# A change to a kernel

A Trainium2 kernel in raw Bass. Each change is traced through the code before it is run; then its result is given, and at the end why.

## The inputs

From the reference program:

~~~python
kernel_name = 'mk_conv_preact_d2_conv_nchw256_r2_8e9379'
~~~

The reference program's inputs, by name, type and shape:

~~~text
x: float32 [16, 128, 32, 32]
L0_conv_router_w: float32 [8, 256]
L0_conv_fused_w: float32 [1024, 16, 3, 3]
L0_conv_shared_w: float32 [128, 16, 1, 1]
L0_conv_gn_shared_g: float32 [128]
L0_conv_gn_shared_b: float32 [128]
L0_conv_expert_g: float32 [8, 128]
L0_conv_expert_b: float32 [8, 128]
L1_conv_qkv_w: float32 [384, 128]
L1_conv_qkv_b: float32 [384]
L1_conv_proj_w: float32 [128, 128]
L1_conv_proj_b: float32 [128]
L1_conv_cpb_w1: float32 [128, 2]
L1_conv_cpb_b1: float32 [128]
L1_conv_cpb_w2: float32 [8, 128]
L1_conv_dw_w: float32 [128, 1, 7, 7]
~~~

## The kernel

This version passes the check below. Parts that the changes do not touch are left out, as marked.

~~~python
from contextlib import ExitStack
import concourse.bass as bass
from concourse import mybir
F32 = mybir.dt.float32
F16 = mybir.dt.float16
BF16 = mybir.dt.bfloat16
I32 = mybir.dt.int32
U32 = mybir.dt.uint32
ALU = mybir.AluOpType
ACT = mybir.ActivationFunctionType
AX = mybir.AxisListType
B, C, H, W = 16, 128, 32, 32
PIX = H * W
HALF = PIX // 2
E = 8
TOP = 2
QD = 32
Q = C // QD
HEADS, HD = 8, 16
WS = 8
TOK = WS * WS
ROWS = H // WS
WROW = PIX // ROWS
PAIRS = (PIX // TOK) // 2
PAD = 3
HP = H + 2 * PAD
DWK = 7
HANK = 64
SLOT = B * HP
EPS = 1e-5
BN = float(1.0 / (1.0 + 1e-5) ** 0.5)
REL = 2 * WS - 1
GC = C // E
SH = 2 * 3 * GC
WPAD = W + 2
RUN = H * WPAD + W
WQ, WK, WV, WP, WSH = (C * n for n in range(5))
RWM = 5 * C
RWS = RWM + E
CW2 = RWS + E
EXG = CW2 + HEADS
EXB = EXG + E
VEC = EXB + E
SHG, SHB, BQ, BK, BV, BP = range(VEC, VEC + 6)
WCOLS = VEC + 6
AV4, AV16, OM = 0, C, 2 * C
PM = 2 * C + QD
CCOLS = PM + 2
ID, ID2, SEL, EYE, ONE, TBL = 0, C, 2 * C, 2 * C + 4 * C, 2 * C + 4 * C + B, 2 * C + 4 * C + B + C
TABLE = WS * REL * WS
TCOLS = TBL + TABLE
G_CONV, G_QKV, G_IMAGE = 6, 8, 16
SM_SETUP, SM_IMAGE = 4, PAIRS + 2
P_QK = 3
P_Y = 3
P_X = 7
SEMS = """
w_loaded x_loaded0 x_loaded1 x_loaded2 x_loaded3
setup_dve setup_act setup_pe setup_pool
xin_loaded xn_saved rows_loaded xn_done chosen chosen_w g_ready
y_copied bn_done aggr_done squares_done sums_done sm_ready setup_read group_read group_square group_var
rstd_done coef_scale coef_shift coefs_done silu_done sum_shared sum_first xr_done
xw_done xr_saved x1_loaded q_hi k_hi q_lo k_lo q_saved k_split k_saved stacked0 stacked1
v_done v_turned vt_done vp_done s_ready s_max mx_done c_hi c_lo ct_done st_ready exp_done pv_done
recip_done o_done acc_done acc_saved vt_clear
tap_zero tap_loaded0 tap_loaded1 tap_loaded2 tap_loaded3 dw_ready dw_copied pe_turned acc_loaded out_done stored settled_sp settled_pool settled_dve
""".split()
def program(nc, x, wa, wx, dw, l1, cst, tmp, out):
    with ExitStack() as ctx:
        def sb(name, shape, dt=F32):
            return ctx.enter_context(nc.sbuf_tensor(name, shape, dt))
        def bank(name):
            return ctx.enter_context(nc.psum_tensor(name, [C, 512], F32))
# ... lines 74 to 83 left out
        xw = sb("xw", [C, PIX])
# ... lines 85 to 98 left out
        cc = sb("cc", [C, CCOLS])
# ... lines 100 to 108 left out
        mv = sb("mv", [C, 3, 2])
# ... lines 110 to 132 left out
        hb = o[:, 0:TABLE]
        free = [y[:, n, :] for n in range(3)] + [xin[:, :], xr[:, :], x1[:, :], xw[:, :], o[:, :]]
        free += [t[:, :, :].rearrange("p t n -> p (t n)").bitcast(F32) for t in (qhl, khl)]
        free.append(pt[:, :, :, :, :].rearrange("p s w i n -> p (s w i n)"))
        free.append(xn[:, :, :].rearrange("p h w -> p (h w)")[:, 0:PIX])
        for t in (kpar[:, :, :, :, :].rearrange("p t w a m -> p (t w a m)").bitcast(F32),
                  vp[:, :, :, :].rearrange("p w i c -> p (w i c)")):
            free += [t[:, 0:PIX], t[:, PIX:2 * PIX]]
        acc = free[0:B]
        g = [bank("g0"), bank("g1")]
        sbk = [bank("s0"), bank("s1")]
        tbk = [bank("t0"), bank("t1")]
        pvb = bank("pv")
        sm = bank("sm")
        smb = sm[:, :].bitcast(BF16)
        xs = nc.dram_tensor("xs", [C, (H + 2) * WPAD], F32).ap()
        sq_d = nc.dram_tensor("sq_d", [2, C, PIX], F16).ap()
        sk_d = nc.dram_tensor("sk_d", [2, C, 2 * PIX], F16).ap()
        acc_d = nc.dram_tensor("acc_d", [B, C, PIX], F32).ap()
        sem = {n: ctx.enter_context(nc.semaphore(n)) for n in SEMS}
        tap_loaded = [sem[f"tap_loaded{n}"] for n in range(4)]
        stacked = [sem["stacked0"], sem["stacked1"]]
        x_loaded = [sem[f"x_loaded{n}"] for n in range(4)]
        def use_base(b):
            last = isinstance(b, int) and b == B - 1
            return 2 * G_CONV + G_QKV + G_IMAGE * b - (G_CONV if last else 0)
        def conv_use(j):
            if isinstance(j, int) and j < 2:
                return (G_CONV + G_QKV) * j
            return use_base(j - 2)
        def qkv_use(j):
            if isinstance(j, int) and j == 0:
                return G_CONV
            last = isinstance(j, int) and j == B - 1
            return use_base(j - 1) + (0 if last else G_CONV)
        def proj_use(b):
            if isinstance(b, int) and b >= B - 2:
                return use_base(b) + (G_QKV if b == B - 2 else 0)
            return use_base(b) + G_CONV + G_QKV
        LAST_USE = proj_use(B - 1) + 2
        def small_slots(b):
            names = [f"max{p}" for p in range(PAIRS)]
            if not (isinstance(b, int) and b >= B - 2):
                names.insert(P_Y, "gn_y")
                names.insert(P_X + 1, "gn_x")
            return {n: k for k, n in enumerate(names)}
        def sm_use(b, name):
            before = SM_IMAGE * b - (2 if isinstance(b, int) and b == B - 1 else 0)
            return SM_SETUP + 5 + small_slots(b)[name] + before
        def images(eng, step):
            step(0, True, True, True)
            with eng.Fori(1, B - 3) as b:
                step(b, True, True, True)
            step(B - 3, True, True, False)
            step(B - 2, True, False, False)
            step(B - 1, False, False, False)
        block = ctx.enter_context(nc.Block())
        @block.sync
        def _(sp):
            xb = x.rearrange("b c h w -> c b (h w)")
            sp.dma_start(w[:, :], wa).then_inc(sem["w_loaded"], 16)
            sp.dma_start(cc[:, :], cst).then_inc(sem["w_loaded"], 16)
            sp.dma_start(tc[:, 0:TCOLS], tmp).then_inc(sem["w_loaded"], 16)
            sp.dma_start(l1s[:, :], l1).then_inc(sem["w_loaded"], 16)
            for n in range(4):
                sp.dma_start(xall[:, 4 * n:4 * n + 4, :], xb[:, 4 * n:4 * n + 4, :]).then_inc(x_loaded[n], 16)
            def load_x(j):
                if not (isinstance(j, int) and j == 0):
                    sp.wait_ge(sem["sum_shared"], j)
                    sp.sem_inc(sem["settled_sp"], 1)
                src = x[j] if isinstance(j, int) else x[bass.ds(j, 1)]
                src = src.rearrange("c h w -> c (h w)") if isinstance(j, int) else src.rearrange("b c h w -> c (b h w)")
                sp.dma_start(xin[:, :], src).then_inc(sem["xin_loaded"], 16)
            def save_xn(j):
                sp.wait_ge(sem["xn_done"], j + 1)
                sp.sem_inc(sem["settled_sp"], 1)
                if not (isinstance(j, int) and j == 0):
                    sp.wait_ge(sem["rows_loaded"], 32 * TOP * j)
                    sp.sem_inc(sem["settled_sp"], 1)
                sp.dma_start(xs, xn[:, :, :].rearrange("p h w -> p (h w)")).then_inc(sem["xn_saved"], 16)
            def save_qk(j):
                sp.wait_ge(sem["q_lo"], 2 * j + 2)
                sp.sem_inc(sem["settled_sp"], 1)
                if not (isinstance(j, int) and j == 0):
                    sp.wait_ge(sem["stacked1"], 96 * j)
                    sp.sem_inc(sem["settled_sp"], 1)
                sp.dma_start(sq_d.rearrange("t c n -> c t n"), qhl[:, :, :]).then_inc(sem["q_saved"], 16)
                sp.wait_ge(sem["k_split"], j + 1)
                sp.sem_inc(sem["settled_sp"], 1)
                sp.dma_start(sk_d.rearrange("t c n -> c t n"),
                             kpar[:, :, :, :, :].rearrange("p t w a m -> p t (w a m)")).then_inc(sem["k_saved"], 16)
            def stack_qk(j, half):
# ... lines 225 to 230 left out
                    sp.wait_ge(sem["st_ready"], PAIRS * (j - 1) + PAIRS // 2 * (half + 1))
                    sp.sem_inc(sem["settled_sp"], 1)
                n, m = HALF * half, 2 * HALF * half
                for part, t in enumerate((0, 1, 0)):
                    sp.dma_start(qs[QD * part:QD * part + QD, :, n:n + HALF],
                                 sq_d[t, :, n:n + HALF].rearrange("(i c) n -> c i n", i=Q)).then_inc(stacked[half], 16)
                for part, t in enumerate((0, 0, 1)):
                    sp.dma_start(ks[QD * part:QD * part + QD, :, m:m + 2 * HALF],
                                 sk_d[t, :, m:m + 2 * HALF].rearrange("(i c) n -> c i n", i=Q)).then_inc(stacked[half], 16)
            def image_acc(b):
                return acc_d[b] if isinstance(b, int) else acc_d[bass.ds(b, 1)].rearrange("b c n -> c (b n)")
            def save_xr(j):
                sp.wait_ge(sem["xr_done"], j + 1)
                sp.sem_inc(sem["settled_sp"], 1)
                sp.dma_start(image_acc(j), xr[:, :]).then_inc(sem["xr_saved"], 16)
            def load_x1(b):
                sp.wait_ge(sem["acc_saved"], 16 * b)
                sp.sem_inc(sem["settled_sp"], 1)
                sp.wait_ge(sem["xr_saved"], 16 * b + 16)
                sp.sem_inc(sem["settled_sp"], 1)
                sp.dma_start(x1[:, :], image_acc(b)).then_inc(sem["x1_loaded"], 16)
            def save_acc(b):
                sp.wait_ge(sem["acc_done"], 2 * b + 2)
                sp.sem_inc(sem["settled_sp"], 1)
                sp.dma_start(image_acc(b), x1[:, :]).then_inc(sem["acc_saved"], 16)
            def step(b, has1, has2, has3):
                load_x1(b)
                if has1:
                    save_qk(b + 1)
                    stack_qk(b + 1, 0)
                if has3:
                    load_x(b + 3)
                    save_xn(b + 3)
                if has2:
                    save_xr(b + 2)
                if has1:
                    stack_qk(b + 1, 1)
                save_acc(b)
# ... lines 269 to 280 left out
            def load_taps(c, s):
                for q in range(Q):
                    at = (QD * q + c) * DWK * HANK
                    sp.dma_start(taps[QD * q:QD * q + QD, s, :, QD * q:QD * q + QD],
                                 bass.AP(dw.tensor, at, [[1, QD], [HANK, DWK], [1, QD]])).then_inc(tap_loaded[s], 16)
# ... lines 286 to 295 left out
        def _(pool):
# ... lines 297 to 309 left out
            def choose(j):
# ... lines 311 to 313 left out
                else:
                    pool.wait_ge(sem["g_ready"], conv_use(j - 1) + G_CONV)
                    pool.wait_ge(sem["coefs_done"], j)
                pool.sem_inc(sem["settled_pool"], 1)
# ... lines 318 to 326 left out
            def load_rows(j):
                pool.wait_ge(sem["xn_saved"], 16 * j + 16)
                pool.sem_inc(sem["settled_pool"], 1)
                for k in range(TOP):
                    e = pool.value_load(rnum[0:1, bass.ds(4 * j + 2 + k, 1)], min_val=0, max_val=E - 1)
                    size = (H + 2) * WPAD
                    for s in range(2):
                        src = bass.AP(xs.tensor, e * (GC * size) + s * WPAD, [[1, 3], [size, GC], [1, RUN]])
                        dst = xsh[SH // 2 * s:SH // 2 * (s + 1), k, :, :].rearrange("p h w -> p (h w)")[:, 0:RUN]
                        pool.dma_start(dst, src).then_inc(sem["rows_loaded"], 16)
            def rsqrt(j, n, count):
                pool.wait_ge(sem["group_var"], 2 * j + n + 1)
                nc.gpsimd.tensor_tensor(rstd[:, 0:count], var[:, 0:count], power[:, 0, 0:count],
                                        ALU.pow).then_inc(sem["rstd_done"], 1)
            def step(b, has1, has2, has3):
                pool.wait_ge(sem["v_turned"], b + 1)
                pool.sem_inc(sem["settled_pool"], 1)
                src = vtmp[:, :].rearrange("p (c y) -> p c y", c=QD)
                dst = vt[:, :].rearrange("p (c s) -> p c s", c=QD)[:, :, bass.ds(b * HP + PAD, H)]
                nc.gpsimd.tensor_copy(dst, src).then_inc(sem["vt_done"], 1)
                if has2:
                    rsqrt(b + 2, 0, 3)
                if has3:
                    choose(b + 3)
                if has2:
                    rsqrt(b + 2, 1, 1)
                if has3:
                    load_rows(b + 3)
# ... lines 355 to 366 left out
            pool.wait_ge(sem["st_ready"], B * PAIRS)
            pool.memset(stack[:, 0:4 * DWK * C], 0.0).then_inc(sem["tap_zero"], 1)
        @block.scalar
        def _(act):
# ... lines 371 to 373 left out
            act.wait_ge(sem["setup_pe"], 2)
            act.activation(xw[:, 0:512], tbk[1][:, :], ACT.Sigmoid, scale=BN).then_inc(sem["setup_act"], 1)
            for n in range(2):
                act.wait_ge(sem["setup_dve"], (14, 19)[n])
                act.activation(rs[:, 8:16], rs[:, 0:8], ACT.Exp, bias=rs[:, 16:17],
                               accum_out=rs[:, 17:18]).then_inc(sem["setup_act"], 1)
            def normalise(j):
                act.wait_ge(sem["xin_loaded"], 16 * j + 16)
                if isinstance(j, int) and j == 0:
                    act.wait_ge(sem["setup_dve"], 9)
                    act.wait_ge(sem["setup_pool"], 1)
                    sc, sh = gn0[:, 0, 0:1], gn0[:, 1, 0:1]
                else:
                    act.wait_ge(sem["xn_saved"], 16 * j)
                    act.wait_ge(sem["g_ready"], conv_use(j - 1) + G_CONV)
                    sc, sh = gn0[:, 0, bass.ds(j, 1)], gn0[:, 1, bass.ds(j, 1)]
                act.activation(xn[:, 1:H + 1, 1:W + 1], xin[:, :].rearrange("p (y x) -> p y x", x=W), ACT.Identity, bias=sh, scale=sc).then_inc(sem["xn_done"], 1)
            def copy_y(j, k):
                u = conv_use(j)
                if k == 0:
                    if isinstance(j, int) and j == 0:
                        act.wait_ge(sem["setup_dve"], 33)
                    else:
                        act.wait_ge(sem["xr_done"], j)
                for h in range(2):
                    act.wait_ge(sem["g_ready"], u + 2 * k + h + 1)
                    act.activation(y[:, k, h * HALF:(h + 1) * HALF], g[h][:, :],
                                   ACT.Identity).then_inc(sem["y_copied"], 1)
            def silu(j):
                act.wait_ge(sem["coefs_done"], j + 1)
                for k in range(3):
                    act.activation(y[:, k, :], y[:, k, :], ACT.Silu, bias=coef[:, 1, k:k + 1],
                                   scale=coef[:, 0, k:k + 1]).then_inc(sem["silu_done"], 1)
            def window(j):
                act.wait_ge(sem["coef_shift"], 2 * j + 2)
                if not (isinstance(j, int) and j == 0):
                    act.wait_ge(sem["g_ready"], qkv_use(j - 1) + G_QKV)
                else:
                    act.wait_ge(sem["setup_dve"], 33)
                src = xr[:, :].rearrange("p (wy r wx c) -> p wy r wx c", wy=ROWS, r=WS, wx=ROWS)
                dst = xw[:, :].rearrange("p (wy wx r c) -> p wy r wx c", wy=ROWS, r=WS, wx=ROWS)
                for wy in range(ROWS):
                    last = act.activation(dst[:, wy], src[:, wy], ACT.Identity, bias=coef2[:, 1:2],
                                          scale=coef2[:, 0:1])
                last.then_inc(sem["xw_done"], 1)
            def v_out(b):
                u = qkv_use(b)
                act.wait_ge(sem["v_turned"], b)
                for h in range(2):
                    act.wait_ge(sem["g_ready"], u + 4 + h + 1)
                    act.activation(vn[:, h * HALF:(h + 1) * HALF], g[h][:, :], ACT.Identity,
                                   bias=w[:, BV:BV + 1]).then_inc(sem["v_done"], 1)
                act.wait_ge(sem["pv_done"], PAIRS * b)
                for h in range(2):
                    act.wait_ge(sem["g_ready"], u + 6 + h + 1)
                    for par in range(2):
                        rows = slice(TOK * par, TOK * par + TOK)
                        act.activation(vp[rows, PAIRS * h:PAIRS * (h + 1), :, HD * par:HD * par + HD],
                                       g[h][rows, :].rearrange("p (w i c) -> p w i c", w=PAIRS, i=Q),
                                       ACT.Identity).then_inc(sem["vp_done"], 1)
            def exponential(b, p):
                s = PAIRS * b + p
                act.wait_ge(sem["st_ready"], s + 1)
                act.wait_ge(sem["pv_done"], PAIRS * b + max(p - 1, 0))
                act.activation(pt[:, p % 2].rearrange("p w i n -> p (w i n)"), tbk[p % 2][:, :],
                               ACT.Exp).then_inc(sem["exp_done"], 1)
            def step(b, has1, has2, has3):
                if has2:
                    copy_y(b + 2, 0)
                for p in range(PAIRS):
                    if has2 and p == P_Y + 1:
                        silu(b + 2)
                    if has3 and p == P_X:
                        normalise(b + 3)
                    exponential(b, p)
                    if has2 and p < TOP:
                        copy_y(b + 2, p + 1)
                if has1:
                    v_out(b + 1)
                if has2:
                    window(b + 2)
            normalise(0)
            for k in range(3):
                copy_y(0, k)
            silu(0)
            normalise(1)
            window(0)
            v_out(0)
            for k in range(3):
                copy_y(1, k)
            silu(1)
            normalise(2)
            window(1)
            images(act, step)
            act.wait_ge(sem["acc_saved"], 16 * B)
            for c in range(QD):
                if c % 2 == 0:
                    act.dma_start(acc[c // 2], acc_d[c // 2]).then_inc(sem["acc_loaded"], 16)
                act.wait_ge(sem["dw_ready"], c + 1)
                src = (sbk + tbk)[c % 4]
                act.activation(vt[:, c * SLOT:c * SLOT + 512], src[:, :], ACT.Identity).then_inc(sem["dw_copied"], 1)
        @block.vector
        def _(dve):
            v = nc.vector
            step_no = [0]
            def link(ins):
                step_no[0] += 1
                ins.then_inc(sem["setup_dve"], 1)
                dve.wait_ge(sem["setup_dve"], step_no[0])
# ... lines 483 to 497 left out
            dve.wait_ge(sem["sm_ready"], 1)
            v.tensor_copy(sgs[:, :, :].rearrange("p b t -> p (b t)"), sm[:, 0:2 * B]).then_inc(sem["setup_read"], 1)
            dve.wait_ge(sem["setup_read"], 1)
            v.tensor_tensor(sva[:, :], sgs[:, :, 0], sgs[:, :, 0], ALU.mult).then_inc(sem["group_square"], 1)
# ... lines 502 to 511 left out
            dve.wait_ge(sem["sm_ready"], 2)
            v.tensor_copy(rs[:, 0:8], sm[0:B, 0:E]).then_inc(sem["setup_read"], 1)
            dve.wait_ge(sem["setup_read"], 2)
            link(v.tensor_copy(rs[:, 40:48], rs[:, 0:8]))
# ... lines 516 to 533 left out
            dve.wait_ge(sem["sm_ready"], 3)
            v.tensor_copy(route[:, :, :].rearrange("p b t -> p (b t)"), sm[:, 0:4 * B]).then_inc(sem["setup_read"], 1)
            dve.wait_ge(sem["setup_read"], 3)
            link(v.tensor_copy(identb[:, :], tc[:, ID:ID + C]))
# ... lines 538 to 541 left out
            dst = bias[:, :].rearrange("p (h m) -> p h m", h=HEADS)
            link(v.tensor_scalar(dst, src, 16.0, None, ALU.mult))
            link(v.scalar_tensor_tensor(out=dst[TOK:C], in0=src[TOK:C], scalar=16.0, in1=dst[TOK:C],
                                        op0=ALU.mult, op1=ALU.subtract))
            dve.wait_ge(sem["sm_ready"], 4)
            v.tensor_tensor(btot[:, :], sm[:, 0:1], w[:, BP:BP + 1], ALU.add).then_inc(sem["setup_read"], 1)
            dve.wait_ge(sem["setup_read"], 4)
            link(v.tensor_scalar(w[:, BQ:BQ + 1], w[:, BQ:BQ + 1], HD ** -0.5, None, ALU.mult))
            def group_sums(j, n, count):
                v.tensor_tensor(sq[:, 0:count], mv[:, 0:count, 0], mv[:, 0:count, 0],
                                ALU.mult).then_inc(sem["squares_done"], 1)
                dve.wait_ge(sem["squares_done"], 2 * j + n + 1)
                v.tensor_tensor(mv[:, 0:count, 1], mv[:, 0:count, 1], sq[:, 0:count],
                                ALU.add).then_inc(sem["sums_done"], 1)
            def group_variance(j, n, count, use):
                dve.wait_ge(sem["sm_ready"], use)
                v.tensor_copy(gs[:, 0:count, :].rearrange("p k t -> p (k t)"),
                              sm[:, 0:2 * count]).then_inc(sem["group_read"], 1)
                dve.wait_ge(sem["group_read"], 2 * j + n + 1)
                v.tensor_tensor(sq[:, 0:count], gs[:, 0:count, 0], gs[:, 0:count, 0],
                                ALU.mult).then_inc(sem["group_square"], 1)
                dve.wait_ge(sem["group_square"], 2 * j + n + 2)
                v.scalar_tensor_tensor(out=var[:, 0:count], in0=gs[:, 0:count, 1], scalar=EPS,
                                       in1=sq[:, 0:count], op0=ALU.add,
                                       op1=ALU.subtract).then_inc(sem["group_var"], 1)
            def y_stats(j, k):
                for h in range(2):
                    dve.wait_ge(sem["y_copied"], 6 * j + 2 * k + h + 1)
                    last = v.bn_stats(st[:, 2 * k + h, :], y[:, k, h * HALF:(h + 1) * HALF])
                if k == 2:
                    last.then_inc(sem["bn_done"], 1)
                    dve.wait_ge(sem["bn_done"], 2 * j + 1)
                    dve.sem_inc(sem["settled_dve"], 1)
                    for k in range(3):
                        last = v.bn_aggr(mv[:, k, :], st[:, 2 * k:2 * k + 2, :].rearrange("p a s -> p (a s)"))
                    last.then_inc(sem["aggr_done"], 1)
                    dve.wait_ge(sem["aggr_done"], 2 * j + 1)
                    group_sums(j, 0, 3)
            def y_coefs(j):
                dve.wait_ge(sem["rstd_done"], 2 * j + 1)
                dve.wait_ge(sem["chosen"], j + 1)
                if not (isinstance(j, int) and j == 0):
                    dve.wait_ge(sem["silu_done"], 3 * j)
                v.tensor_tensor(coef[:, 0, :], rstd[:, :], gb[:, 0, :], ALU.mult).then_inc(sem["coef_scale"], 1)
                dve.wait_ge(sem["coef_scale"], 2 * j + 1)
                v.tensor_tensor(shift[:, :], gs[:, :, 0], coef[:, 0, :], ALU.mult).then_inc(sem["coef_shift"], 1)
                dve.wait_ge(sem["coef_shift"], 2 * j + 1)
                v.tensor_tensor(coef[:, 1, :], gb[:, 1, :], shift[:, :], ALU.subtract).then_inc(sem["coefs_done"], 1)
            def residual(j, part):
                wk = [(route[:, j, k:k + 1] if isinstance(j, int)
                       else route[:, :, :].rearrange("p b t -> p (b t)")[:, bass.ds(4 * j + k, 1)]) for k in range(TOP)]
                if part == 0:
                    dve.wait_ge(sem["silu_done"], 3 * j + 1)
                    if not (isinstance(j, int) and j == 0):
                        dve.wait_ge(sem["xr_saved"], 16 * j)
                        dve.wait_ge(sem["xw_done"], j)
                    v.tensor_tensor(xr[:, :], y[:, 0, :], xin[:, :], ALU.add).then_inc(sem["sum_shared"], 1)
                    return
                if part == 1:
                    dve.wait_ge(sem["silu_done"], 3 * j + 2)
                    dve.wait_ge(sem["sum_shared"], j + 1)
                    v.scalar_tensor_tensor(out=xr[:, :], in0=y[:, 1, :], scalar=wk[0], in1=xr[:, :],
                                           op0=ALU.mult, op1=ALU.add).then_inc(sem["sum_first"], 1)
                    return
                dve.wait_ge(sem["silu_done"], 3 * j + 3)
                dve.wait_ge(sem["sum_first"], j + 1)
                v.scalar_tensor_tensor(out=xr[:, :], in0=y[:, 2, :], scalar=wk[1], in1=xr[:, :],
                                       op0=ALU.mult, op1=ALU.add).then_inc(sem["xr_done"], 1)
                dve.wait_ge(sem["xr_done"], j + 1)
                for h in range(2):
                    last = v.bn_stats(st[:, h, :], xr[:, h * HALF:(h + 1) * HALF])
                last.then_inc(sem["bn_done"], 1)
                dve.wait_ge(sem["bn_done"], 2 * j + 2)
                dve.sem_inc(sem["settled_dve"], 1)
                v.bn_aggr(mv[:, 0, :], st[:, 0:2, :].rearrange("p a s -> p (a s)")).then_inc(sem["aggr_done"], 1)
                dve.wait_ge(sem["aggr_done"], 2 * j + 2)
                group_sums(j, 1, 1)
            def x_coefs(j):
                dve.wait_ge(sem["rstd_done"], 2 * j + 2)
                v.tensor_copy(coef2[:, 0:1], rstd[:, 0:1]).then_inc(sem["coef_scale"], 1)
                v.scalar_tensor_tensor(out=coef2[:, 1:2], in0=gs[:, 0, 0:1], scalar=-1.0, in1=rstd[:, 0:1],
                                       op0=ALU.mult, op1=ALU.mult).then_inc(sem["coef_shift"], 1)
            def maxima(b, p):
                s = PAIRS * b + p
                dve.wait_ge(sem["s_ready"], s + 1)
                v.tensor_reduce(mx[:, :], sbk[p % 2][:, :].rearrange("p (h m) -> p h m", h=HEADS), AX.X,
                                ALU.max).then_inc(sem["s_max"], 1)
                dve.wait_ge(sem["s_max"], s + 1)
                v.tensor_copy(cm[:, 0:HEADS], mx[:, :]).then_inc(sem["c_hi"], 1)
                dve.wait_ge(sem["c_hi"], s + 1)
                v.tensor_tensor(cm[:, HEADS:2 * HEADS], mx[:, :], cm[:, 0:HEADS], ALU.subtract).then_inc(sem["c_lo"], 1)
            def outputs(b, r):
                n = ROWS * b + r
                dve.wait_ge(sem["pv_done"], PAIRS * b + 2 * r + 2)
                v.reciprocal(rec[:, :], pvb[:, WROW:2 * WROW]).then_inc(sem["recip_done"], 1)
                dve.wait_ge(sem["recip_done"], n + 1)
                if r == 0 and not (isinstance(b, int) and b == 0):
                    dve.wait_ge(sem["acc_done"], 2 * b)
                v.tensor_tensor(o[:, r * WROW:(r + 1) * WROW].rearrange("p (r x c) -> p x r c", r=WS, x=ROWS),
                                pvb[:, 0:WROW].rearrange("p (x r c) -> p x r c", r=WS, x=ROWS),
                                rec[:, :].rearrange("p (x r c) -> p x r c", r=WS, x=ROWS),
                                ALU.mult).then_inc(sem["o_done"], 1)
            def split_qk(b, n):
                dst, col, used, each, hi, lo = ((qhl, BQ, "q_saved", 16, "q_hi", "q_lo"),
                                                (khl, BK, "k_split", 1, "k_hi", "k_lo"))[n]
                dve.wait_ge(sem[used], each * b)
                for h in range(2):
                    part = slice(h * HALF, (h + 1) * HALF)
                    dve.wait_ge(sem["g_ready"], qkv_use(b) + 2 * n + h + 1)
                    v.tensor_scalar(dst[:, 0, part], g[h][:, :], w[:, col:col + 1], None,
                                    ALU.add).then_inc(sem[hi], 1)
                for h in range(2):
                    part = slice(h * HALF, (h + 1) * HALF)
                    dve.wait_ge(sem[hi], 2 * b + h + 1)
                    v.scalar_tensor_tensor(out=dst[:, 1, part], in0=g[h][:, :], scalar=w[:, col:col + 1],
                                           in1=dst[:, 0, part], op0=ALU.add, op1=ALU.subtract
                                           ).then_inc(sem[lo], 1)
            def part_k(b):
                dve.wait_ge(sem["k_lo"], 2 * b + 2)
                dve.wait_ge(sem["k_saved"], 16 * b)
                for t in range(2):
                    for par in range(2):
                        last = v.tensor_scalar(kpar[:, t, :, par, :], khl[:, t, :].rearrange("p (w m) -> p w m", m=TOK),
                                               cc[:, PM + par:PM + par + 1], None, ALU.mult)
                last.then_inc(sem["k_split"], 1)
            def turn_v(b):
                dve.wait_ge(sem["v_done"], 2 * b + 2)
                dve.wait_ge(sem["vt_done"], b)
                v.transpose(vtmp[:, :].rearrange("p (c y) -> p y c", c=QD),
                            vn[:, :].rearrange("p (y x) -> p y x", x=W)[:, :, ::-1]).then_inc(sem["v_turned"], 1)
            def step(b, has1, has2, has3):
                if has2:
                    y_stats(b + 2, 0)
                for p in range(PAIRS):
                    s = PAIRS * b + p
                    if has2 and p == P_Y:
                        group_variance(b + 2, 0, 3, sm_use(b, "gn_y"))
                    if has2 and p == P_X:
                        group_variance(b + 2, 1, 1, sm_use(b, "gn_x"))
                    dve.wait_ge(sem["sm_ready"], sm_use(b, f"max{p}"))
                    dve.wait_ge(sem["st_ready"], s)
                    v.tensor_copy(ct[0:2 * HEADS, :], smb[0:2 * HEADS, 0:C]).then_inc(sem["ct_done"], 1)
                    if p < PAIRS - 1:
                        maxima(b, p + 1)
                    if has2 and p == P_Y:
                        y_coefs(b + 2)
                    if has2 and p == P_X:
                        x_coefs(b + 2)
                    if p % 2 == 0 and p:
                        outputs(b, p // 2 - 1)
                    if has2 and p < TOP:
                        y_stats(b + 2, p + 1)
                    if has1 and p == P_QK:
                        split_qk(b + 1, 0)
                        split_qk(b + 1, 1)
                    if has1 and p == P_QK + 1:
                        part_k(b + 1)
                    if has2 and p >= P_X - 3 and p < P_X:
                        residual(b + 2, p - P_X + 3)
                if has1:
                    maxima(b + 1, 0)
                outputs(b, ROWS - 1)
                u = proj_use(b)
                for h in range(2):
                    dve.wait_ge(sem["g_ready"], u + h + 1)
                    dve.wait_ge(sem["x1_loaded"], 16 * b + 16)
                    part = slice(h * HALF, (h + 1) * HALF)
                    v.scalar_tensor_tensor(out=x1[:, part], in0=g[h][:, :], scalar=btot[:, 0:1], in1=x1[:, part],
                                           op0=ALU.add, op1=ALU.add).then_inc(sem["acc_done"], 1)
                if has1:
                    turn_v(b + 1)
            for k in range(3):
                y_stats(0, k)
            group_variance(0, 0, 3, SM_SETUP + 1)
            y_coefs(0)
            residual(0, 0)
            residual(0, 1)
            residual(0, 2)
            group_variance(0, 1, 1, SM_SETUP + 2)
            x_coefs(0)
# ... lines 722 to 736 left out
            def turn_back(b):
                dve.wait_ge(sem["dw_copied"], QD)
                if b >= 2:
                    dve.wait_ge(sem["g_ready"], LAST_USE + 2 * (b - 1))
                src = vt[:, :].rearrange("p (c s) -> p s c", c=QD)[:, H * b:H * b + H, :]
                v.transpose((vn, vtmp)[b % 2][:, :].rearrange("p (y x) -> p y x", x=W), src
                            ).then_inc(sem["pe_turned"], 1)
            turn_back(0)
            dve.wait_ge(sem["acc_loaded"], 16 * B)
            for b in range(B):
                if b + 1 < B:
                    turn_back(b + 1)
                for h in range(2):
                    dve.wait_ge(sem["g_ready"], LAST_USE + 2 * b + h + 1)
                    part = slice(h * HALF, (h + 1) * HALF)
                    v.tensor_tensor(acc[b][:, part], g[h][:, :], acc[b][:, part], ALU.add).then_inc(sem["out_done"], 1)
        @block.tensor
        def _(pe):
# ... lines 755 to 769 left out
               stop=True).then_inc(sem["sm_ready"], 1)
            pe.wait_ge(sem["setup_dve"], 11)
            mm(sm[0:B, 0:E], smv[:, :, 0], w[:, RWM:RWM + E], start=True, stop=False)
            mm(sm[0:B, 0:E], smv[:, :, 1], w[:, RWS:RWS + E], start=False, stop=True).then_inc(sem["sm_ready"], 1)
            pe.wait_ge(sem["setup_dve"], 28)
            mm(sm[:, 0:4 * B], tc[0:B, ONE:ONE + C], rb[:, :, :].rearrange("p b t -> p (b t)"), start=True,
               stop=True).then_inc(sem["sm_ready"], 1)
            pe.wait_ge(sem["setup_read"], 3)
            mm(sm[:, 0:1], w[:, WP:WP + C], w[:, BV:BV + 1], start=True, stop=True).then_inc(sem["sm_ready"], 1)
            pe.wait_ge(sem["setup_dve"], 34)
            def convolve(j, k):
                first = isinstance(j, int) and j == 0
                if k == 0:
                    pe.wait_ge(sem["xn_done"], j + 1)
                    for h in range(2):
                        if isinstance(j, int) and j == 1:
                            pe.wait_ge(sem["vp_done"], 2 * h + 2)
                        elif isinstance(j, int) and j == 2:
                            pe.wait_ge(sem["y_copied"], G_CONV + 2 * TOP + h + 1)
                        elif not first:
                            pe.wait_ge(sem["acc_done"], 2 * (j - 3) + h + 1)
                        mm(g[h][:, :], w[:, WSH:WSH + C], xn[:, 1 + 16 * h:17 + 16 * h, 1:W + 1], start=True,
                           stop=True).then_inc(sem["g_ready"], 1)
                    return
                if k == 1:
                    pe.wait_ge(sem["rows_loaded"], 32 * TOP * (j + 1))
                    pe.wait_ge(sem["chosen_w"], 16 * TOP * (j + 1))
                for h in range(2):
                    pe.wait_ge(sem["y_copied"], 6 * j + 2 * (k - 1) + h + 1)
                    for dy in range(2):
                        last = mm(g[h][:, :], wsel[:, k - 1, C * dy:C * dy + C],
                                  xsh[:, k - 1, dy + 16 * h:dy + 16 * h + 16, 0:W], start=(dy == 0), stop=(dy == 1))
                    last.then_inc(sem["g_ready"], 1)
            def average(j, n, count, before, col):
                pe.wait_ge(sem["sums_done"], 2 * j + n + 1)
                if before is not None:
                    pe.wait_ge(sem["ct_done"], before)
                    pe.wait_ge(sem["group_read"], 2 * j + n)
                elif n or j:
                    pe.wait_ge(sem["group_read"], 2 * j + n)
                mm(sm[:, 0:2 * count], cc[:, col:col + C], mv[:, 0:count, :].rearrange("p k t -> p (k t)"),
                   start=True, stop=True).then_inc(sem["sm_ready"], 1)
            def project_qk(b):
                pe.wait_ge(sem["xw_done"], b + 1)
                if isinstance(b, int) and b == B - 1:
                    pe.wait_ge(sem["acc_done"], 2 * (b - 2) + 2)
                elif isinstance(b, int) and b == 0:
                    pe.wait_ge(sem["y_copied"], G_CONV)
                else:
                    pe.wait_ge(sem["y_copied"], G_CONV * b + 2 * G_CONV)
                for n, col in enumerate((WQ, WK)):
                    for h in range(2):
                        if n:
                            pe.wait_ge(sem["q_lo"], 2 * b + h + 1)
                        mm(g[h][:, :], w[:, col:col + C], xw[:, h * HALF:(h + 1) * HALF], start=True,
                           stop=True).then_inc(sem["g_ready"], 1)
            def project_v(b):
                nat = xw[:, :].rearrange("p (wy wx r c) -> p wy r wx c", wy=ROWS, r=WS, wx=ROWS)
                for h in range(2):
                    pe.wait_ge(sem["k_lo"], 2 * b + h + 1)
                    for k in range(2):
                        last = mm(g[h][:, k * WROW:(k + 1) * WROW], w[:, WV:WV + C], nat[:, 2 * h + k],
                                  start=True, stop=True)
                    last.then_inc(sem["g_ready"], 1)
            def project_vt(b):
                wv = w[:, WV:WV + C].rearrange("p (i t c) -> p t i c", i=Q, t=2)
                for h in range(2):
                    pe.wait_ge(sem["v_done"], 2 * b + h + 1)
                    for n in range(PAIRS):
                        win = PAIRS * h + n
                        for par in range(2):
                            last = mm(g[h][TOK * par:TOK * par + TOK, n * TOK:n * TOK + TOK],
                                      xw[:, win * TOK:win * TOK + TOK], wv[:, par], start=True, stop=True)
                    last.then_inc(sem["g_ready"], 1)
            def scores(b, p):
                s = PAIRS * b + p
                if p == 0:
                    pe.wait_ge(sem["stacked0"], 96 * b + 96)
                if p == PAIRS // 2:
                    pe.wait_ge(sem["stacked1"], 96 * b + 96)
                pe.wait_ge(sem["s_max"], PAIRS * b + max(p - 1, 0))
                bk = sbk[p % 2]
                mm(bk[:, :], ident2[:, :], bias[:, :], start=True, stop=False, skip_group_check=True)
                for i in range(Q):
                    for n in range(2):
                        at = (2 * p + n) * TOK
                        last = mm(bk[TOK * n:TOK * n + TOK, C * i:C * i + C], qs[0:3 * QD, i, at:at + TOK],
                                  ks[0:3 * QD, i, 2 * at:2 * at + C], start=False, stop=(i == Q - 1), skip_group_check=True)
                last.then_inc(sem["s_ready"], 1)
            def turned_scores(b, p):
                s = PAIRS * b + p
                pe.wait_ge(sem["exp_done"], PAIRS * b + max(p - 1, 0))
                bk = tbk[p % 2][:, :].rearrange("p (w i n) -> p i w n", w=2, i=Q)
                for i in range(Q):
                    mm(bk[:, i], bias[:, C * i:C * i + C], ident2[:, :], start=(i == 0), stop=False,
                       skip_group_check=True)
                for i in range(Q):
                    for n in range(2):
                        at = (2 * p + n) * TOK
                        mm(bk[:, i, n], ks[0:3 * QD, i, 2 * at:2 * at + C], qs[0:3 * QD, i, at:at + TOK],
                           start=False, stop=False, skip_group_check=True)
                pe.wait_ge(sem["ct_done"], s + 1)
                for i in range(Q):
                    last = mm(bk[:, i], sel[:, C * i:C * i + C], ct[:, :], start=False, stop=(i == Q - 1),
                              skip_group_check=True)
                last.then_inc(sem["st_ready"], 1)
            def values(b, p):
                s = PAIRS * b + p
                pe.wait_ge(sem["exp_done"], s + 1)
                if p == 0:
                    pe.wait_ge(sem["vp_done"], 4 * b + 4)
                if p % 2 == 0:
                    pe.wait_ge(sem["o_done"], ROWS * b + p // 2)
                at = (p % 2) * 2 * TOK
                for n in range(2):
                    for i in range(Q):
                        mm(pvb[QD * i:QD * i + QD, at + n * TOK:at + n * TOK + TOK], vp[:, 2 * p + n, i, :],
                           pt[:, p % 2, n, i, :], start=True, stop=True)
                for i in range(Q):
                    last = mm(pvb[QD * i:QD * i + QD, WROW + at:WROW + at + 2 * TOK], cc[:, OM:OM + QD],
                              pt[:, p % 2, :, i, :], start=True, stop=True)
                last.then_inc(sem["pv_done"], 1)
            def turn_maxima(b, p, has2):
                pe.wait_ge(sem["c_lo"], PAIRS * b + p + 1)
                pe.wait_ge(sem["ct_done"], PAIRS * b + p)
                pe.wait_ge(sem["group_read"], min(2 * b + 4, 2 * B) if isinstance(b, int) and not has2 else 2 * b + 4 + (p >= P_Y) + (p >= P_X))
                nc.tensor.transpose(smb[0:2 * HEADS, 0:C], cm[:, :], identb[:, :]).then_inc(sem["sm_ready"], 1)
            def step(b, has1, has2, has3):
                if has2:
                    convolve(b + 2, 0)
                for p in range(PAIRS):
                    if p + 1 < PAIRS:
                        scores(b, p + 1)
                    if has2 and p == P_Y:
                        average(b + 2, 0, 3, PAIRS * b + P_Y, AV16)
                    if has2 and p == P_X:
                        average(b + 2, 1, 1, PAIRS * b + P_X, AV4)
                    turn_maxima(b, p, has2)
                    if p:
                        values(b, p - 1)
                    turned_scores(b, p)
                    if has2 and p < TOP:
                        convolve(b + 2, p + 1)
                    if has1 and p == P_QK:
                        project_qk(b + 1)
                if has1:
                    scores(b + 1, 0)
                    project_v(b + 1)
                values(b, PAIRS - 1)
                if has1:
                    project_vt(b + 1)
                pe.wait_ge(sem["o_done"], ROWS * b + ROWS)
                for h in range(2):
                    if has1:
                        pe.wait_ge(sem["vp_done"], 4 * (b + 1) + 2 * h + 2)
                    else:
                        pe.wait_ge(sem["acc_done"], 2 * (B - 2) + h + 1)
                    mm(g[h][:, :], w[:, WP:WP + C], o[:, h * HALF:(h + 1) * HALF], start=True,
                       stop=True).then_inc(sem["g_ready"], 1)
            for k in range(3):
                convolve(0, k)
            average(0, 0, 3, None, AV16)
            average(0, 1, 1, None, AV4)
            project_qk(0)
            project_v(0)
            project_vt(0)
            for k in range(3):
                convolve(1, k)
            average(1, 0, 3, None, AV16)
            average(1, 1, 1, None, AV4)
            scores(0, 0)
            images(pe, step)
            for c in range(QD):
                pe.wait_ge(tap_loaded[c % 4], 16 * Q * (c // 4 + 1))
                if c >= 4:
                    pe.wait_ge(sem["dw_copied"], c - 3)
                else:
                    pe.wait_ge(sem["vt_done"], B)
                bk = (sbk + tbk)[c % 4]
                for dy in range(DWK):
                    last = mm(bk[:, :], taps[:, c % 4, dy, :], vt4[:, c, :, dy:dy + H], start=(dy == 0),
                              stop=(dy == DWK - 1))
                last.then_inc(sem["dw_ready"], 1)
            for b in range(B):
                pe.wait_ge(sem["pe_turned"], b + 1)
                for h in range(2):
                    if b:
                        pe.wait_ge(sem["out_done"], 2 * (b - 1) + h + 1)
                    else:
                        pe.wait_ge(sem["acc_done"], 2 * (B - 1) + h + 1)
                    mm(g[h][:, :], w[:, WP:WP + C], (vn, vtmp)[b % 2][:, h * HALF:(h + 1) * HALF], start=True,
                       stop=True).then_inc(sem["g_ready"], 1)
def _lay_out(np, a):
    f = np.float32
# ... lines 964 to 1005 left out
def kernel(**inputs):
# ... lines 1007 to 1012 left out
    args = {k: nc.dram_tensor(k, v.shape, mybir.dt.from_np(v.dtype), kind="ExternalInput").ap()
            for k, v in arrays.items()}
    out = nc.dram_tensor("out", (B, C, H, W), F32, kind="ExternalOutput").ap()
# ... lines 1016 to 1019 left out
~~~

## The check

Each version is built for the chip and then run in the instruction-level simulator with its race detector on. The run must end, and the outputs must be finite and agree with the reference within bounds. A version can fail by a data race, a semaphore race, a deadlock, NaN or inf, wrong values, a read of memory that it has not written, or a refusal by the build. The simulator fills memory that was never written with NaN and refuses most reads of bytes that still belong to an earlier tile.

## Change 1, to the kernel above

~~~diff
--- before.py
+++ after.py
@@ -53,7 +53,7 @@
 SM_SETUP, SM_IMAGE = 4, PAIRS + 2
 P_QK = 3
 P_Y = 3
-P_X = 7
+P_X = 5
 SEMS = """
 w_loaded x_loaded0 x_loaded1 x_loaded2 x_loaded3
 setup_dve setup_act setup_pe setup_pool
@@ -173,8 +173,8 @@
         def small_slots(b):
             names = [f"max{p}" for p in range(PAIRS)]
             if not (isinstance(b, int) and b >= B - 2):
-                names.insert(P_Y, "gn_y")
-                names.insert(P_X + 1, "gn_x")
+                names.insert(P_Y + 1, "gn_y")
+                names.append("gn_x")
             return {n: k for k, n in enumerate(names)}
         def sm_use(b, name):
             before = SM_IMAGE * b - (2 if isinstance(b, int) and b == B - 1 else 0)
@@ -443,15 +443,15 @@
                 for p in range(PAIRS):
                     if has2 and p == P_Y + 1:
                         silu(b + 2)
-                    if has3 and p == P_X:
-                        normalise(b + 3)
                     exponential(b, p)
+                    if has1 and p == 0:
+                        window(b + 1)
                     if has2 and p < TOP:
                         copy_y(b + 2, p + 1)
                 if has1:
                     v_out(b + 1)
-                if has2:
-                    window(b + 2)
+                if has3:
+                    normalise(b + 3)
             normalise(0)
             for k in range(3):
                 copy_y(0, k)
@@ -463,7 +463,6 @@
                 copy_y(1, k)
             silu(1)
             normalise(2)
-            window(1)
             images(act, step)
             act.wait_ge(sem["acc_saved"], 16 * B)
             for c in range(QD):
@@ -674,32 +673,31 @@
                     y_stats(b + 2, 0)
                 for p in range(PAIRS):
                     s = PAIRS * b + p
-                    if has2 and p == P_Y:
-                        group_variance(b + 2, 0, 3, sm_use(b, "gn_y"))
-                    if has2 and p == P_X:
-                        group_variance(b + 2, 1, 1, sm_use(b, "gn_x"))
                     dve.wait_ge(sem["sm_ready"], sm_use(b, f"max{p}"))
                     dve.wait_ge(sem["st_ready"], s)
                     v.tensor_copy(ct[0:2 * HEADS, :], smb[0:2 * HEADS, 0:C]).then_inc(sem["ct_done"], 1)
                     if p < PAIRS - 1:
                         maxima(b, p + 1)
                     if has2 and p == P_Y:
+                        group_variance(b + 2, 0, 3, sm_use(b, "gn_y"))
                         y_coefs(b + 2)
-                    if has2 and p == P_X:
-                        x_coefs(b + 2)
+                    if has1 and p == P_QK + 1:
+                        split_qk(b + 1, 1)
                     if p % 2 == 0 and p:
                         outputs(b, p // 2 - 1)
                     if has2 and p < TOP:
                         y_stats(b + 2, p + 1)
                     if has1 and p == P_QK:
                         split_qk(b + 1, 0)
-                        split_qk(b + 1, 1)
                     if has1 and p == P_QK + 1:
                         part_k(b + 1)
-                    if has2 and p >= P_X - 3 and p < P_X:
-                        residual(b + 2, p - P_X + 3)
+                    if has2 and p >= P_X:
+                        residual(b + 2, p - P_X)
                 if has1:
                     maxima(b + 1, 0)
+                if has2:
+                    group_variance(b + 2, 1, 1, sm_use(b, "gn_x"))
+                    x_coefs(b + 2)
                 outputs(b, ROWS - 1)
                 u = proj_use(b)
                 for h in range(2):
@@ -800,29 +798,27 @@
                         last = mm(g[h][:, :], wsel[:, k - 1, C * dy:C * dy + C],
                                   xsh[:, k - 1, dy + 16 * h:dy + 16 * h + 16, 0:W], start=(dy == 0), stop=(dy == 1))
                     last.then_inc(sem["g_ready"], 1)
-            def average(j, n, count, before, col):
+            def average(j, n, count, col, maxima=0):
                 pe.wait_ge(sem["sums_done"], 2 * j + n + 1)
-                if before is not None:
-                    pe.wait_ge(sem["ct_done"], before)
+                if n or not (isinstance(j, int) and j == 0):
                     pe.wait_ge(sem["group_read"], 2 * j + n)
-                elif n or j:
-                    pe.wait_ge(sem["group_read"], 2 * j + n)
+                pe.wait_ge(sem["ct_done"], maxima)
                 mm(sm[:, 0:2 * count], cc[:, col:col + C], mv[:, 0:count, :].rearrange("p k t -> p (k t)"),
                    start=True, stop=True).then_inc(sem["sm_ready"], 1)
-            def project_qk(b):
-                pe.wait_ge(sem["xw_done"], b + 1)
-                if isinstance(b, int) and b == B - 1:
-                    pe.wait_ge(sem["acc_done"], 2 * (b - 2) + 2)
-                elif isinstance(b, int) and b == 0:
-                    pe.wait_ge(sem["y_copied"], G_CONV)
-                else:
-                    pe.wait_ge(sem["y_copied"], G_CONV * b + 2 * G_CONV)
-                for n, col in enumerate((WQ, WK)):
-                    for h in range(2):
-                        if n:
-                            pe.wait_ge(sem["q_lo"], 2 * b + h + 1)
-                        mm(g[h][:, :], w[:, col:col + C], xw[:, h * HALF:(h + 1) * HALF], start=True,
-                           stop=True).then_inc(sem["g_ready"], 1)
+            def project_qk(b, n):
+                if n == 0:
+                    pe.wait_ge(sem["xw_done"], b + 1)
+                    if isinstance(b, int) and b == B - 1:
+                        pe.wait_ge(sem["acc_done"], 2 * (b - 2) + 2)
+                    elif isinstance(b, int) and b == 0:
+                        pe.wait_ge(sem["y_copied"], G_CONV)
+                    else:
+                        pe.wait_ge(sem["y_copied"], G_CONV * b + 2 * G_CONV)
+                for h in range(2):
+                    if n:
+                        pe.wait_ge(sem["q_lo"], 2 * b + h + 1)
+                    mm(g[h][:, :], w[:, (WQ, WK)[n]:(WQ, WK)[n] + C], xw[:, h * HALF:(h + 1) * HALF], start=True,
+                       stop=True).then_inc(sem["g_ready"], 1)
             def project_v(b):
                 nat = xw[:, :].rearrange("p (wy wx r c) -> p wy r wx c", wy=ROWS, r=WS, wx=ROWS)
                 for h in range(2):
@@ -892,7 +888,8 @@
             def turn_maxima(b, p, has2):
                 pe.wait_ge(sem["c_lo"], PAIRS * b + p + 1)
                 pe.wait_ge(sem["ct_done"], PAIRS * b + p)
-                pe.wait_ge(sem["group_read"], min(2 * b + 4, 2 * B) if isinstance(b, int) and not has2 else 2 * b + 4 + (p >= P_Y) + (p >= P_X))
+                pe.wait_ge(sem["group_read"], min(2 * b + 4, 2 * B) if isinstance(b, int) and not has2
+                           else 2 * b + 4 + (p > P_Y))
                 nc.tensor.transpose(smb[0:2 * HEADS, 0:C], cm[:, :], identb[:, :]).then_inc(sem["sm_ready"], 1)
             def step(b, has1, has2, has3):
                 if has2:
@@ -900,22 +897,24 @@
                 for p in range(PAIRS):
                     if p + 1 < PAIRS:
                         scores(b, p + 1)
-                    if has2 and p == P_Y:
-                        average(b + 2, 0, 3, PAIRS * b + P_Y, AV16)
-                    if has2 and p == P_X:
-                        average(b + 2, 1, 1, PAIRS * b + P_X, AV4)
                     turn_maxima(b, p, has2)
                     if p:
                         values(b, p - 1)
+                    if has1 and p == P_QK + 1:
+                        project_qk(b + 1, 1)
                     turned_scores(b, p)
+                    if has2 and p == P_Y:
+                        average(b + 2, 0, 3, AV16, PAIRS * b + p + 1)
                     if has2 and p < TOP:
                         convolve(b + 2, p + 1)
                     if has1 and p == P_QK:
-                        project_qk(b + 1)
+                        project_qk(b + 1, 0)
                 if has1:
                     scores(b + 1, 0)
                     project_v(b + 1)
                 values(b, PAIRS - 1)
+                if has2:
+                    average(b + 2, 1, 1, AV4, PAIRS * (b + 1))
                 if has1:
                     project_vt(b + 1)
                 pe.wait_ge(sem["o_done"], ROWS * b + ROWS)
@@ -928,15 +927,16 @@
                        stop=True).then_inc(sem["g_ready"], 1)
             for k in range(3):
                 convolve(0, k)
-            average(0, 0, 3, None, AV16)
-            average(0, 1, 1, None, AV4)
-            project_qk(0)
+            average(0, 0, 3, AV16)
+            average(0, 1, 1, AV4)
+            project_qk(0, 0)
+            project_qk(0, 1)
             project_v(0)
             project_vt(0)
             for k in range(3):
                 convolve(1, k)
-            average(1, 0, 3, None, AV16)
-            average(1, 1, 1, None, AV4)
+            average(1, 0, 3, AV16)
+            average(1, 1, 1, AV4)
             scores(0, 0)
             images(pe, step)
             for c in range(QD):
~~~

### Trace

1. The hunks, in diff order.
- `P_X` goes from 7 to 5. It now only places `residual`.
- `small_slots`: `gn_y` goes after `max3` and `gn_x` goes last. These are counts of `sm_ready`.
- Act `step`: `window(b + 1)` follows exponential 0 (xr, coef2, xw). `normalise(b + 3)` moves to the end (xin, xn).
- Act prologue: `window(1)` is removed.
- DVE `step`: `group_variance` n=0 follows the ct copy at p=3, `split_qk(b+1, 1)` moves to p=4, the residual parts run at p=5,6,7, and `group_variance` n=1 with `x_coefs` comes after `maxima(b+1, 0)`.
- PE: `average` has a new signature and waits, `project_qk` takes n, `turn_maxima` has a new `group_read` count, and the calls in `step` and the prologue move.

2. Slot counts. PAIRS = 8. The names are max0..max3, gn_y, max4..max7, gn_x. PE issues transposes 0..3, `average(b + 2, 0, ...)` after `turned_scores(b, 3)`, transposes 4..7, and then `average(b + 2, 1, ...)`, so the order is the same. With base 4+5=9, step 0 has max0=9, gn_y=13, max4=14, gn_x=18, and step 1 starts at 19. Four setup increments and four prologue averages make 8, so max0 of step 0 is the ninth. For b=14, before=140, with 8 slots. For b=15, before=150-2=148=140+8. The counts agree.

3. Bank `sm`: can an average overwrite unread maxima, or the reverse? `average(b+2, 0, 3, AV16, PAIRS * b + p + 1)` waits for `ct_done` 8b+4, which covers the copy of max3. Transpose 4 waits for `group_read` 2b+4+1, the read of gn_y for image b+2 (2j+1=2b+5). gn_x waits for `ct_done` 8b+8. Transpose 0 of step b+1 waits for 2(b+1)+4=2b+6, which is gn_x's read. At b=14 and 15 the value is min(...)=32=2B, all the reads there are. In the prologue, `maxima=0` makes a wait that is already met, and j=1, n=0 still waits for `group_read` 2. PE and DVE therefore do not meet in this bank.

4. DVE at p=3: can `group_variance` wait for ever? It needs PE's average, which follows `turned_scores(b,3)`. That needs `exp_done` 8b+2 and `ct_done` 8b+4, and the ct copy precedes `group_variance`. `maxima(b,4)` in between needs `scores(b,4)`, which PE issues at the top of p=3. `sums_done` 2j+1 comes from `y_stats(b+2,2)` at p=1. Then `y_coefs` needs `rstd_done` from Pool. Pool's earlier work is `load_rows(b+2)`, which needs `xn_saved` and so `normalise(b+2)`, now at the end of Act's step b-1. That is earlier work and does not depend on DVE p=3 of step b. No cycle.

5. The split projection. `project_qk(b+1, 0)` at PE p=3 waits for `xw_done` b+2, which `window(b+1)` gives after exponential (b,0), and for `y_copied` 6(b+3), met by `copy_y(b+2,2)` at Act p=1. DVE `split_qk(b+1, 0)` at p=3 follows. At p=4 PE runs scores 5, transpose 4 (needs `c_lo` 8b+5 from DVE p=3), values 3, then `project_qk(b+1, 1)` gated by `q_lo` 2(b+1)+h+1. Does DVE wait for something behind it? At p=4 DVE does the ct copy, maxima 5 and `split_qk(b+1, 1)`. These need transpose 4, scores 5 and the K projection, all before `turned_scores(b,4)`. `outputs(b,1)` needs `pv_done` 8b+4, from values 3, also ahead. Values 4 at PE p=5 needs `o_done` 4b+2, which DVE p=4 gives. Banks g0 and g1 have no other user between the two halves, so the order of `g_ready` increments stays conv, q, k, v, vt, proj. `part_k` still follows both `k_lo` counts.

6. xw and xr. `window(j)` with j=b+1 waits for `g_ready` `qkv_use(j-1)+8`, so the last read of xw for image b is done. For j=1 that is 6+8=14, of 20 in the prologue. For j=15 it is `use_base(13)`, then +6+8, with conv(15) issued in step 13, as `qkv_use` assumes. Is xr overwritten before the later window reads it? `residual(b+2,0)` waits for `xw_done` b+2, meaning windows 0..b+1, and for `xr_saved` 16(b+2). That closes it. Windows now cover 0 plus 1..15 through has1, so none is lost.

7. coef2. `x_coefs(b+2)` overwrites it at the end of DVE's step b. `window(b+1)` must have read it. DVE passed `xw_done` b+2 in residual part 0 at p=5. The window's own wait, `coef_shift` 2(b+1)+2, is `x_coefs(b+1)`, at the end of DVE's step b-1. In the prologue `x_coefs(0)` precedes `residual(1, 0)`. Its placement is in left-out lines, which the diff does not alter.

8. rstd, var, gs, mv. `rsqrt(b+2,1)` writes rstd only after `group_var` 2j+2, behind `y_coefs` on DVE. `group_variance` n=1 writes var after DVE passed `rstd_done` 2j+1, so Pool's read is over. mv is rewritten at p=7, after `sm_ready` gn_y was waited at p=3, so PE's read of mv is complete. In the next step mv is rewritten only after gn_x was waited for.

9. xin and xn. `normalise(b+3)` needs `xin_loaded`. SP's `load_x(b+3)` needs `sum_shared` b+3 from DVE p=5. DVE gets `silu_done` from `silu(b+2)` at Act p=4, after `coefs_done` from DVE p=3. xn is rewritten after `xn_saved` 16j and the conv of b+2. `load_x(b+4)` overwrites xin after `residual(b+3,0)`, which needs `silu(b+3)`, later on Act than `normalise(b+3)`. Ordered.

10. SP deadlock: `save_xn(b+3)` now waits for Act's end of step, and `save_xr(b+2)` and `stack_qk(b+1,1)` stand behind it. Does Act's end need either? `v_out(b+1)` needs project_v, behind `scores(b+1,0)`, which needs stacked0. SP issues that before `load_x`. Its vp part needs values(b,7) and project_vt. PE puts `average(b+2,1,...)` between them, needing `sums_done` from DVE p=7. That residual needs `xr_saved` for image b+1, saved in SP's step b-1. So `normalise` is reached and SP proceeds. stacked1 of image b+1 is first needed at PE p=3 of step b+1.

11. DVE's tail. `maxima(b+1,0)` precedes the gn_x wait, and PE issues scores(b+1,0) before it too. project_v needs `k_lo` from p=4. The average then follows values(b,7), which needs no o_done of r=3. `x_coefs` needs Pool's second rsqrt, behind `choose(b+3)`, whose printed waits (`g_ready` conv b+2, `coefs_done` b+3) are met at p=3. Part of `choose` is left out. `outputs(b,3)` follows, then PE's `o_done` 4b+4. No cycle.

12. Act's step start: `copy_y(b+2,0)` waits for `xr_done` b+2, DVE p=7 of step b-1, so y is free. `window(b+1)` before `copy_y(b+2,1)` waits only for step b-1 work.

13. Operands are the same tensors as before, so no new legality question arises and no space is added. Weighing: no fault was found on the printed lines. The riskiest new access is `window(b+1)` reading xr and coef2 a step later, closed by `dve.wait_ge(sem["xw_done"], j)` in residual part 0. The next is the SP and Act chain of step 10. The forecast is that the version passes. What remains uncertain is the left-out prologue and `choose` lines.

Verdict before the run: it passes the check (chance of passing: 90 in 100).

### Result

The version passed the check.

## Why change 1 passed

A near version failed with a data race:

~~~text
PsumBankConflict: PSUM bank conflict (core 0): DVE READ(sm) and the earlier PE WRITE(sm) both use PSUM bank 7, partitions 0-31, and nothing orders them: the earlier instruction is PE instruction #331 and engine DVE is only synchronized with PE instructions through #330.
Prior Instruction I-3370 :  PE Matmult wait:S[group_read]>=4 out=[dt.float32@sm_set+128:[[512, 128], [1, 6]]] in=[dt.float32@mv_set:[[6, 128], [1, 6]], dt.float32@cc_set+128:[[290, 128], [1, 128]]] start_tensor_calc=True stop_tensor_calc=True tile_size=(128, 128) tile_position=(0, 0)  update:S[sm_ready]++1
[cut]
~~~

From that version to this one (the hunks that bear on the fault; one other is left out):

~~~diff
--- before.py
+++ after.py
@@ -146,5 +146,4 @@
         sm = bank("sm")
         smb = sm[:, :].bitcast(BF16)
-        average_of = sm[:, C:C + 6]
         xs = nc.dram_tensor("xs", [C, (H + 2) * WPAD], F32).ap()
         sq_d = nc.dram_tensor("sq_d", [2, C, PIX], F16).ap()
@@ -800,9 +799,10 @@
                                   xsh[:, k - 1, dy + 16 * h:dy + 16 * h + 16, 0:W], start=(dy == 0), stop=(dy == 1))
                     last.then_inc(sem["g_ready"], 1)
-            def average(j, n, count, col):
+            def average(j, n, count, col, maxima=0):
                 pe.wait_ge(sem["sums_done"], 2 * j + n + 1)
                 if n or not (isinstance(j, int) and j == 0):
                     pe.wait_ge(sem["group_read"], 2 * j + n)
-                mm(average_of[:, 0:2 * count], cc[:, col:col + C], mv[:, 0:count, :].rearrange("p k t -> p (k t)"),
+                pe.wait_ge(sem["ct_done"], maxima)
+                mm(sm[:, 0:2 * count], cc[:, col:col + C], mv[:, 0:count, :].rearrange("p k t -> p (k t)"),
                    start=True, stop=True).then_inc(sem["sm_ready"], 1)
             def project_qk(b, n):
@@ -886,7 +886,9 @@
                               pt[:, p % 2, :, i, :], start=True, stop=True)
                 last.then_inc(sem["pv_done"], 1)
-            def turn_maxima(b, p):
+            def turn_maxima(b, p, has2):
                 pe.wait_ge(sem["c_lo"], PAIRS * b + p + 1)
                 pe.wait_ge(sem["ct_done"], PAIRS * b + p)
+                pe.wait_ge(sem["group_read"], min(2 * b + 4, 2 * B) if isinstance(b, int) and not has2
+                           else 2 * b + 4 + (p > P_Y))
                 nc.tensor.transpose(smb[0:2 * HEADS, 0:C], cm[:, :], identb[:, :]).then_inc(sem["sm_ready"], 1)
             def step(b, has1, has2, has3):
@@ -896,7 +898,5 @@
                     if p + 1 < PAIRS:
                         scores(b, p + 1)
-                    turn_maxima(b, p)
-                    if has2 and p == P_Y:
-                        average(b + 2, 0, 3, AV16)
+                    turn_maxima(b, p, has2)
                     if p:
                         values(b, p - 1)
@@ -904,4 +904,6 @@
                         project_qk(b + 1, 1)
                     turned_scores(b, p)
+                    if has2 and p == P_Y:
+                        average(b + 2, 0, 3, AV16, PAIRS * b + p + 1)
                     if has2 and p < TOP:
                         convolve(b + 2, p + 1)
@@ -913,5 +915,5 @@
                 values(b, PAIRS - 1)
                 if has2:
-                    average(b + 2, 1, 1, AV4)
+                    average(b + 2, 1, 1, AV4, PAIRS * (b + 1))
                 if has1:
                     project_vt(b + 1)
~~~

The place where this could most easily have broken is bank `sm`, which PE and DVE share for the turned maxima and the group averages.

In the near version `average(b + 2, 0, 3, AV16)` stood right after `turn_maxima(b, p)`. It wrote `average_of = sm[:, C:C + 6]` with no `ct_done` wait. The columns differ from those of the maxima, but the bank is the same. The message names Matmult I-3370, waiting for `S[group_read]>=4` (2·2+0, so j=2, b=0), as PE #331, while DVE is synchronized only through #330. The DVE read is likely `v.tensor_copy(ct[0:2 * HEADS, :], smb[0:2 * HEADS, 0:C])` at p=3, whose latest PE wait is for transpose 3 (its `st_ready` wait is for earlier PE work).

In the passing version the average follows `turned_scores(b, p)` and waits for `pe.wait_ge(sem["ct_done"], maxima)`, with maxima = 8b+4, which is 4 at b=0. In the other direction, `turn_maxima` waits for `group_read` 2b+4+(p > P_Y). The average at the end of the step waits for 8(b+1).

The deciding rule is in the message and in the Trainium skill's PSUM page: two engines must be ordered by bank and 32-partition quadrant, and disjoint columns do not help. The page gives error 1004 and mostly wrong read data for such a collision.

The trace in hindsight. The forecast was right. Step 3 decided it: it asks about overwritten values, but its `ct_done` 8b+4 and 8b+8 and `group_read` 2b+5 and 2b+6 are the counts that also keep the engines apart in the bank. Recounted: gn_y of b=0 is slot 13, max4 is 14 and gn_x is 18; at b=14 and 15 the minimum is 32.

Steps 7 and 11 leaned in part on left-out lines (prologue, `choose`), and step 10 on the partly left-out `stack_qk`. The pass settles those doubts for the simulator: no deadlock and no reported race on coef2 or in the SP chain. A run on the chip is not run.

To carry over. When a matmul into a PSUM bank shared with another engine's reads is moved, check that PE waits for the last read of that bank and quadrant, and that the next write waits for the read of this result, even where the columns are disjoint.
